# Interleaving the sorted-list scatters with the row reordering on the GpSimd queue

A Trainium2 kernel in raw Bass, reviewed for correctness before it was run.

## The reference

~~~python
import numpy as np
import jax
import jax.numpy as jnp
def _softmax(x, axis=-1):
    return jax.nn.softmax(x, axis=axis)
def _gelu(x):
    return jax.nn.gelu(x, approximate=True)
def _silu(x):
    return jax.nn.silu(x)
def _sigmoid(x):
    return jax.nn.sigmoid(x)
def _layernorm(x, axis=-1, eps=1e-5):
    m = jnp.mean(x, axis=axis, keepdims=True)
    v = jnp.var(x, axis=axis, keepdims=True)
    return (x - m) / jnp.sqrt(v + eps)
def _scatter_add(tgt, idx, src, axis=0):
    return tgt.at[idx].add(src)
def _segment_sum(src, seg, n):
    return jax.ops.segment_sum(src, seg, n)
kernel_name = 'mk_adj_preln_d2_adj_256_02dfce'
def setup_inputs(seed: int = 0):
    np.random.seed(seed)
    _w = jnp.asarray
    def _rec_inputs():
        import jax
        import jax.numpy as jnp
        _gk = jax.random.key(seed)
        x = -0.000929 + 1 * jax.random.normal(jax.random.fold_in(_gk, 1), (8192, 256), jnp.float32)
        _a = jax.random.bernoulli(jax.random.fold_in(_gk, 2), 0.000488281, (8192, 8192))
        _a = jnp.logical_or(_a, jnp.swapaxes(_a, -1, -2))
        _a = jnp.logical_or(_a, jnp.eye(8192, dtype=bool))
        adj = _a.astype(jnp.int32)
        return x, adj
    x, adj = _rec_inputs()
    def _L0_gnn_setup():
        import jax, jax.numpy as jnp
        import numpy as np
        NEG_INF = -1000000000.0
        LEAKY_SLOPE = 0.2
        key = jax.random.key(seed)
        k1, k2, k3, k4 = jax.random.split(key, 4)
        N, F_IN, F_OUT = (4096, 256, 256)
        h = jax.random.normal(k1, (N, F_IN), dtype=jnp.float32)
        adj = jax.random.randint(k2, (N, N), 0, 2, dtype=jnp.int32)
        W = jax.random.normal(k3, (F_IN, F_OUT), dtype=jnp.float32) / np.sqrt(F_IN)
        a = jax.random.normal(k4, (2 * F_OUT,), dtype=jnp.float32) / np.sqrt(2 * F_OUT)
        return {'h': h, 'adj': adj, 'W': W, 'a': a}
    _L0_gnn_all = _L0_gnn_setup()
    _L0_gnn_in = {k: v for k, v in _L0_gnn_all.items() if k in ('W', 'a', )}
    del _L0_gnn_all
    def _L1_gnn_setup():
        import jax, jax.numpy as jnp
        import numpy as np
        N, D = (8192, 256)
        NEG_BIG = -9000000000000000.0
        key = jax.random.key(seed)
        k1, k2, k3 = jax.random.split(key, 3)
        h = jax.random.normal(k1, (N, D), dtype=jnp.float32)
        adj = jax.random.randint(k2, (N, N), 0, 2, dtype=jnp.int32)
        bound = np.sqrt(6.0 / (2 * D + 1)).astype(np.float32)
        a = jax.random.uniform(k3, (2 * D, 1), dtype=jnp.float32, minval=-bound, maxval=bound)
        return {'h': h, 'adj': adj, 'a': a}
    _L1_gnn_all = _L1_gnn_setup()
    _L1_gnn_in = {k: v for k, v in _L1_gnn_all.items() if k in ('a', )}
    del _L1_gnn_all
    return {
        "x": x,
        "adj": adj,
        "L0_gnn_W": _L0_gnn_in["W"],
        "L0_gnn_a": _L0_gnn_in["a"],
        "L1_gnn_a": _L1_gnn_in["a"],
    }
def reference(x, adj, L0_gnn_W, L0_gnn_a, L1_gnn_a):
    import jax
    import jax.numpy as jnp
    def _L0_gnn_ref(h, adj, W, a):
        import jax, jax.numpy as jnp
        import numpy as np
        NEG_INF = -1000000000.0
        LEAKY_SLOPE = 0.2
        Wh = h @ W
        F_OUT = Wh.shape[1]
        e_left = Wh @ a[:F_OUT]
        e_right = Wh @ a[F_OUT:]
        e = e_left[:, None] + e_right[None, :]
        e = jnp.where(adj == 0, jnp.float32(NEG_INF), e)
        attention = jax.nn.softmax(e, axis=1)
        h_prime = attention @ Wh
        return jax.nn.leaky_relu(h_prime, negative_slope=LEAKY_SLOPE)
    def _L1_gnn_ref(h, adj, a):
        import jax, jax.numpy as jnp
        import numpy as np
        N, D = (8192, 256)
        NEG_BIG = -9000000000000000.0
        d = h.shape[1]
        h1 = h @ a[:d]
        h2 = h @ a[d:]
        e = jax.nn.leaky_relu(h1 + h2.T, negative_slope=0.01)
        attention = jnp.where(adj > 0, e, NEG_BIG)
        attention = jax.nn.softmax(attention, axis=1)
        return attention @ h
    h = jnp.maximum(_layernorm(x, axis=-1), 0.0)
    x = x + _L0_gnn_ref(h, adj, L0_gnn_W, L0_gnn_a)
    h = jnp.maximum(_layernorm(x, axis=-1), 0.0)
    x = x + _L1_gnn_ref(h, adj, L1_gnn_a)
    return x
_drawn_inputs = setup_inputs
def setup_inputs(seed=0):
    import zlib
    import numpy as np
    out = dict(_drawn_inputs(seed))
    spreads = {}
    factors = {}
    for name, (base, spread) in spreads.items():
        noise = np.random.default_rng([zlib.crc32(name.encode()), seed]).standard_normal(out[name].shape)
        drawn = base * np.exp(spread * noise) if base else spread * noise
        out[name] = jnp.asarray(drawn.astype(out[name].dtype))
    for name, factor in factors.items():
        out[name] = (out[name] * factor).astype(out[name].dtype)
    return out
~~~

## The kernel before

This version passed the check below.

Parts that the change does not touch are left out, as marked.

~~~python
import concourse.bass as bass
from concourse import mybir
from contextlib import ExitStack
import math
EDGE = 0.000488281
MOST = 24
ND = 20
def slot_counts(n, tiles, rows):
    p = 2 * EDGE - EDGE * EDGE
    chance = [math.exp(math.lgamma(n) - math.lgamma(k + 1) - math.lgamma(n - k) + k * math.log(p)
                       + (n - 1 - k) * math.log(1 - p)) for k in range(MOST)]
    counts = []
    for m in range(tiles):
        c = 1
        while c < MOST:
            above = max(0.0, 1.0 - math.fsum(chance[:c]))
            r = tiles * rows
            if r * above + 4 * math.sqrt(r * above * (1 - above)) + 1 <= rows * m:
                break
            c += 1
        counts.append(c)
    return counts
def two_layer_graph_attention(nc, x, adj, w0, a0, a1, pack_w, key_w, key_pos, ident, tri, caps, row_ids, out):
# ... lines 24 to 26 left out
    ALU = mybir.AluOpType
    ACT = mybir.ActivationFunctionType
    AX = mybir.AxisListType
    RMAX = bass.bass_isa.ReduceOp.max
    P = 128
    N, D = x.shape
    T = N // P
    EPS = 1e-5
    SLOPE0 = 0.2
    SLOPE1 = 0.01
    VS = 2048.0
    BITS = 16
    WPB = P // BITS
    HALF = BITS // 2
    PAIR = 0x0101
    ROW = D + 2
    DV = D + 1
    Q = 4
    QC = N // Q
    QB = QC // P
    XC = 8
    EDGES = [0, 2] + list(range(XC, N // P + 1, XC))
    NCH = len(EDGES) - 1
    TAKE = 24
    XB = 4
    LAG = 6
    UN = 4
    VU = 16
    NPK = 4
    PKL = 3
    NX = 4
    SP0 = ND
    NS = T - SP0
    assert NS % UN == 0 and UN == NX == NPK
    KW = 16
    KPB = P // KW
    NK = N // KW
    HK = NK // 2
    HT = 16
    KT = 2 * HT
    SLOTS = MOST
    DEG, OWN, H1S = SLOTS, SLOTS + 1, SLOTS + 2
    REC = SLOTS + 3
    KC = 20
    KC0 = 3
    NOTHING = -1e30
    SORT = NS + UN
    ROUNDS = 3
    pk_d = nc.dram_tensor("packed_adj", (T, P, T * WPB), u16).ap()
    x1_d = nc.dram_tensor("x_after_layer0", (T, P, D), f32).ap()
    h_d = nc.dram_tensor("h_of_layer1", (N + 1, ROW), f32).ap()
    rec_d = nc.dram_tensor("sorted_lists", (NS * P, REC), i32).ap()
    h1_d = nc.dram_tensor("h1_row", (T, P), f32).ap()
    x1s_d = nc.dram_tensor("x_after_layer0_sorted", (NS * P, D), f32).ap()
# ... lines 81 to 84 left out
    with outer:
        banks = outer.enter_context(nc.psum_tensor("banks", [P, 8, 512], f32))
        bank = [banks[:, i, :] for i in range(8)]
        h1all = outer.enter_context(nc.sbuf_tensor("h1all", [P, T], f32))
        h2all = outer.enter_context(nc.sbuf_tensor("h2all", [P, T], f32))
        rec = outer.enter_context(nc.sbuf_tensor("rec", [P, NS, REC], i32))
        rec_f = rec[:, :, :].bitcast(f32)
        capv = outer.enter_context(nc.sbuf_tensor("capv", [P, NS], f32))
        cnt = outer.enter_context(nc.sbuf_tensor("cnt", [P, NS], f32))
        full = outer.enter_context(nc.sbuf_tensor("full", [P, 4], f32))
        idf = outer.enter_context(nc.sbuf_tensor("idf", [P, P], f32))
        ctx = ExitStack()
        with ctx:
            def sb(name, shape, dt):
                return ctx.enter_context(nc.sbuf_tensor(name, shape, dt))
            def sem(name):
                return ctx.enter_context(nc.semaphore(name))
            SH = 4
            HV = sb("HV", [P, T + SH, ROW], f32)
            H = HV[:, SH:T + SH, :]
# ... lines 105 to 143 left out
            ki = tail[:, NK + UN * KT:NK + 2 * UN * KT].rearrange("p (u s) -> p u s", u=UN).bitcast(i32)
            ktop = sb("ktop", [P, UN, KT], f32)
            kb = sb("kb", [P, UN, KT], f32)
            kone = kraw.bitcast(f16)[:, 0:UN * ROUNDS * KT]\
                .rearrange("p (u s) -> p u s", u=UN)
            c24 = sb("c24", [P, UN, SLOTS], f32)
            kbase = ktop
            kc = sb("kc", [P, UN, ROUNDS, KT], f32)
            fl = sb("fl", [P, 4], f32)
            cnt8 = sb("cnt8", [P, UN], f32)
            trib = sb("trib", [P, 2 * P], f16)
            own = sb("own", [P, NS], i32)
            low = tail.bitcast(f16)
            over = low[:, 0:(KC + 1) * NS].rearrange("p (k m) -> p k m", k=KC + 1)
            scanb = low[:, (KC + 1) * NS:(2 * KC + 1) * NS].rearrange("p (k m) -> p k m", k=KC)
            scana = w_sb[:, :, :].rearrange("p c n -> p (c n)").bitcast(f16)[:, 0:KC * NS]\
                .rearrange("p (k m) -> p k m", k=KC)
            member = hT[:, :, :, :].rearrange("p b c n -> p (b c n)").bitcast(f16)[:, 0:KC * NS]\
                .rearrange("p (k m) -> p k m", k=KC)
            prod = tail[:, 0:KC * NS].rearrange("p (k m) -> p k m", k=KC)
            sums2 = sb("sums2", [P, 2, KC], f16)
            pbs = sb("pbs", [P, KC], f32)
            rsum = sb("rsum", [P, NS], f32)
            rank = sb("rank", [P, NS], i32)
            fence = sb("fence", [P, 2], f32)
            mv1 = sb("mv1", [P, 2], f32)
            h12 = sb("h12", [P, 2], f32)
            std1 = sb("std1", [P, 1], f32)
            rstd1 = sb("rstd1", [P, 1], f32)
            nmr1 = sb("nmr1", [P, 1], f32)
            pkps = [bank[0], bank[1]]
            acc = [bank[2], bank[3]]
            tps = [bank[4], bank[5]]
            wps = [bank[3], bank[6], bank[7]]
            kps = [bank[6], bank[7]]
            const_in = sem("const_in")
            w_in = sem("w_in")
            warm = sem("warm")
            x_in = [sem(f"x_in{i}") for i in range(XB)]
            adj_in = [sem(f"adj_in{i}") for i in range(Q)]
            xt_in = [sem(f"xt_in{i}") for i in range(NX)]
            ones_set = sem("ones_set")
            ucol_ready = sem("ucol_ready")
            st_ready = sem("st_ready")
            mv_ready = sem("mv_ready")
            std_ready = sem("std_ready")
            rstd_ready = sem("rstd_ready")
            nmr_ready = sem("nmr_ready")
            h_ready = sem("h_ready")
            hT_ready = sem("hT_ready")
            proj_ready = sem("proj_ready")
            wh_ready = sem("wh_ready")
            rmax_ready = sem("rmax_ready")
            M_ready = sem("M_ready")
            nM_ready = sem("nM_ready")
            p0_ready = sem("p0_ready")
            p0s_ready = sem("p0s_ready")
            vhi_ready = sem("vhi_ready")
            v0_ready = sem("v0_ready")
            conv_done = sem("conv_done")
            quarters_seen = sem("quarters_seen")
            quarters_due = sem("quarters_due")
            masks_due = sem("masks_due")
            keys_due = sem("keys_due")
            pack_done = sem("pack_done")
            pk_ready = sem("pk_ready")
            pk_out = [sem(f"pk_out{i}") for i in range(NPK)]
            adjT_ready = sem("adjT_ready")
            acc_ready = sem("acc_ready")
            rden_ready = sem("rden_ready")
            tr_ready = sem("tr_ready")
            ysb_ready = sem("ysb_ready")
            lr_ready = sem("lr_ready")
            x1_ready = sem("x1_ready")
            st1_ready = sem("st1_ready")
            mv1_ready = sem("mv1_ready")
            std1_ready = sem("std1_ready")
            rstd1_ready = sem("rstd1_ready")
            nmr1_ready = sem("nmr1_ready")
            hh_ready = sem("hh_ready")
            h12_ready = sem("h12_ready")
            h12_kept = sem("h12_kept")
            keys_ps = sem("keys_ps")
            top_ready = sem("top_ready")
            keys_used = sem("keys_used")
            dec_ready = sem("dec_ready")
            c24_ready = sem("c24_ready")
            dummy_set = sem("dummy_set")
            dummy_out = sem("dummy_out")
            hh_ones = sem("hh_ones")
            sort_ready = sem("sort_ready")
            totals_ready = sem("totals_ready")
            rank_ps = sem("rank_ps")
            rank_ready = sem("rank_ready")
            scattered = sem("scattered")
            rec_in = sem("rec_in")
            x1_out = [sem(f"x1_out{i}") for i in range(NX)]
            xs_in = [sem(f"xs_in{i}") for i in range(SH)]
            xs_out = [sem(f"xs_out{i}") for i in range(SH)]
            hh_out = [sem(f"hh_out{i}") for i in range(NX)]
            block = ctx.enter_context(nc.Block())
            SPARSE, DENSE = SP0, -NS
            CONVERTS = list(range(T - 2 * Q * 4 - 4, T - 4, 4))
            PACKS = {CONVERTS[Q - 1] + 2: 0, CONVERTS[2 * Q - 1] + 2: 1}
            UNPACKS = {CONVERTS[Q - 1] + 3: 0, CONVERTS[2 * Q - 1] + 3: 1}
            def offset(t):
                return SPARSE if t < NS else DENSE
            @block.sync
            def _(sp):
                def load_chunk(c):
                    if c >= XB:
                        sp.wait_ge(x_in[c % XB], c // XB * 16)
                    sp.dma_start(H[:, EDGES[c]:EDGES[c + 1], 0:D],
                                 x_v[:, EDGES[c]:EDGES[c + 1], :]).then_inc(x_in[c % XB], 16)
                load_chunk(0)
                sp.dma_start(w_sb[:, :, 1:DV], w0.rearrange("(c p) n -> p c n", p=P)).then_inc(w_in, 16)
                sp.dma_start(arow, a0[D:2 * D].rearrange("(o n) -> o n", o=1)
                             .partition_broadcast(P)).then_inc(w_in, 16)
                sp.dma_start(idf[:, :], ident).then_inc(w_in, 16)
                for c in range(1, NCH):
                    load_chunk(c)
                sp.dma_start(a1row[:, :, :], a1.rearrange("(o s n) b -> o s (n b)", o=1, s=2)
                             .partition_broadcast(P)).then_inc(const_in, 16)
                sp.dma_start(packw[:, :], pack_w).then_inc(const_in, 16)
                sp.dma_start(keyw[:, :], key_w).then_inc(const_in, 16)
                sp.dma_start(keypos[:, :], key_pos.rearrange("(o n) -> o n", o=1)).then_inc(const_in, 16)
                sp.dma_start(trib[:, :], tri).then_inc(const_in, 16)
                sp.dma_start(capv[:, :], caps.rearrange("(o n) -> o n", o=1).partition_broadcast(P))\
                    .then_inc(const_in, 16)
                sp.dma_start(own[:, :], row_ids).then_inc(const_in, 16)
                sp.wait_ge(dummy_set, 2)
                sp.dma_start(h_d[0:1, :], hh[0:1, 0, :]).then_inc(dummy_out, 16)
                sp.wait_ge(hh_ones, 1)
                def load(t, off, first):
                    for q in range(Q):
                        if not first:
                            sp.wait_ge(conv_done, t * Q - Q + q + 1)
                        sp.dma_start(adj_i[:, q, :], adj_v[bass.ds(t + off, 1), :, q * QC:(q + 1) * QC]
                                     .rearrange("o p n -> p (o n)")).then_inc(adj_in[q], 16)
                def load_x(t, off, b, first):
                    if not first:
                        sp.wait_ge(x1_ready, t - NX + 1)
                    sp.dma_start(xt[:, b, :], x_v[:, bass.ds(t + off, 1), :]
                                 .rearrange("p o d -> p (o d)")).then_inc(xt_in[b], 16)
                def store_words(t, off, pb):
                    sp.wait_ge(pk_ready, t + 1)
                    sp.dma_start(pk_d[bass.ds(t + off, 1), :, :].rearrange("o p n -> p (o n)"),
                                 pk[:, pb, :]).then_inc(pk_out[pb], 16)
                def store(t, off, b):
                    sp.wait_ge(x1_ready, t + 1)
                    sp.dma_start(x1_d[bass.ds(t + off, 1), :, :].rearrange("o p n -> p (o n)"),
                                 x1[:, b, :]).then_inc(x1_out[b], 16)
                    sp.wait_ge(h12_kept, 3 * t + 3)
                    sp.dma_start(h_d[bass.ds((t + off) * P + 1, P), :], hh[:, b, :]).then_inc(hh_out[b], 16)
                def whole(t):
                    load(t, offset(t), t == 0)
                    load_x(t, offset(t), t % NX, t < NX)
                    if t >= PKL:
                        store_words(t - PKL, offset(t - PKL), (t - PKL) % NPK)
                    if t >= LAG:
                        store(t - LAG, offset(t - LAG), (t - LAG) % NX)
                def steps(k, off):
                    for j in range(UN):
                        t = k * UN + j
                        load(t, off, False)
                        load_x(t, off, j % NX, False)
                        store_words(t - PKL, off, (j - PKL) % NPK)
                        store(t - LAG, off, (j - LAG) % NX)
                for t in range(2 * UN):
                    whole(t)
                with sp.Fori(2, NS // UN) as k:
                    steps(k, SPARSE)
                for t in range(NS, NS + 2 * UN):
                    whole(t)
                with sp.Fori(NS // UN + 2, T // UN) as k:
                    steps(k, DENSE)
                sp.wait_ge(scattered, 16 * NS)
                sp.dma_start(rec[:, :, :], rec_d.rearrange("(m p) c -> p m c", p=P)).then_inc(rec_in, 16)
                for t in range(T - PKL, T):
                    store_words(t, DENSE, t % NPK)
                for t in range(T - LAG, T):
                    store(t, DENSE, t % NX)
                sp.wait_ge(rec_in, 16)
                for b in range(NPK):
                    sp.wait_ge(pk_out[b], 16 * (T // NPK))
                for b in range(NX):
                    sp.wait_ge(x1_out[b], 16 * (T // NX))
                    sp.wait_ge(hh_out[b], 16 * (T // NX))
            @block.gpsimd
            def _(pool):
                nc.gpsimd.memset(eps[:, :], EPS).then_inc(ones_set, 1)
                nc.gpsimd.memset(hh[0:1, 0, 0:DV], 0.0).then_inc(dummy_set, 1)
                nc.gpsimd.memset(hh[0:1, 0, DV:ROW], NOTHING).then_inc(dummy_set, 1)
                nc.gpsimd.memset(HV[:, SH:T + SH, D:ROW], 1.0).then_inc(ones_set, 1)
                nc.gpsimd.memset(ones[:, :], 1.0).then_inc(ones_set, 1)
                pool.wait_ge(dummy_out, 16)
                nc.gpsimd.memset(hh[:, :, D:DV], 1.0).then_inc(hh_ones, 1)
                pool.wait_ge(rmax_ready, 1)
                nc.gpsimd.partition_all_reduce(Mb[:, :], rmax[:, :], P, RMAX).then_inc(M_ready, 1)
                pool.wait_ge(rank_ready, 1)
                for m in range(NS):
                    pool.indirect_dma_start(rec_d, bass.IndirectOffsetOnAxis(ap=rank[:, m:m + 1], axis=0),
                                            rec[:, m, :], None).then_inc(scattered, 16)
                for b in range(NX):
                    pool.wait_ge(x1_out[b], 16 * (NS // NX))
                def order_rows(m):
                    pool.wait_ge(xs_in[m % SH], 16 * (m // SH + 1))
                    pool.indirect_dma_start(x1s_d, bass.IndirectOffsetOnAxis(ap=rank[:, m:m + 1], axis=0),
                                            HV[:, T + m % SH, 0:D], None).then_inc(xs_out[m % SH], 16)
                for m in range(NS):
                    if m >= SH:
                        pool.wait_ge(xs_out[m % SH], 16 * (m // SH))
                    pool.dma_start(HV[:, T + m % SH, 0:D], x1_d[SP0 + m, :, :]).then_inc(xs_in[m % SH], 16)
                    if m >= 2:
                        order_rows(m - 2)
                order_rows(NS - 2)
                order_rows(NS - 1)
                for i in range(SH):
                    pool.wait_ge(xs_out[i], 16 * (NS // SH))
            @block.scalar
            def _(act):
                def convert(t, b, qs, first):
                    for q in qs:
                        act.wait_ge(adj_in[q], (t + 1) * 16)
                        if not first and q == qs[0]:
                            act.wait_ge(pack_done, t - 1)
                        act.sem_inc(quarters_seen, 1)
                        nc.scalar.activation(adj_f[:, b, q * QC:(q + 1) * QC], adj_i[:, q, :],
                                             ACT.Copy, saturate=False).then_inc(conv_done, 1)
                def roots(c):
                    act.wait_ge(mv_ready, EDGES[c + 1])
                    nc.scalar.activation(std[:, EDGES[c]:EDGES[c + 1]], mv[:, EDGES[c]:EDGES[c + 1], 1],
                                         ACT.Sqrt, bias=eps[:, :]).then_inc(std_ready, 1)
                def copy_hT(t):
                    act.wait_ge(tr_ready, t + 1)
                    if t >= 2:
                        act.wait_ge(proj_ready, t - 1)
                    nc.scalar.activation(hT[:, t % 2, :, :].rearrange("p c n -> p (c n)"),
                                         tps[t % 2][:, 0:D], ACT.Copy).then_inc(hT_ready, 1)
                def relus(c):
                    act.wait_ge(nmr_ready, c + 1)
                    for t in range(EDGES[c], EDGES[c + 1]):
                        nc.scalar.activation(H[:, t, 0:D], H[:, t, 0:D], ACT.Relu,
                                             scale=rstd[:, t:t + 1],
                                             bias=nmr[:, t:t + 1]).then_inc(h_ready, 1)
                        if t >= 2:
                            copy_hT(t - 2)
                        if t in CONVERTS:
                            k = CONVERTS.index(t)
                            convert(k // Q, k // Q, [k % Q], True)
                act.wait_ge(ones_set, 1)
                nc.scalar.activation(std1[:, :], eps[:, :], ACT.Sqrt, bias=eps[:, :]).then_inc(warm, 1)
                roots(0)
                relus(0)
                roots(1)
                for c in range(2, NCH):
                    roots(c)
                    if c == NCH - 1:
                        act.wait_ge(warm, 1)
                        nc.scalar.activation(std1[:, :], eps[:, :], ACT.Exp).then_inc(warm, 1)
                    relus(c - 1)
                relus(NCH - 1)
                copy_hT(T - 2)
                copy_hT(T - 1)
                act.wait_ge(wh_ready, T)
                act.wait_ge(nM_ready, 1)
                nc.scalar.activation(p0[:, :], scores, ACT.Exp, bias=nM[:, :]).then_inc(p0_ready, 1)
                act.wait_ge(p0s_ready, 1)
                def weigh(t, first):
                    if not first:
                        act.wait_ge(v0_ready, t - SH + 1)
                    nc.scalar.activation(V0[:, t, 0, 0:DV], H[:, t, 0:DV], ACT.Copy,
                                         scale=p0s[:, bass.ds(t, 1)]).then_inc(vhi_ready, 1)
                for t in range(SH):
                    weigh(t, True)
                for t in range(SH, VU):
                    weigh(t, False)
                with act.Fori(1, T // VU) as k:
                    for j in range(VU):
                        weigh(k * VU + j, False)
                def finish(t, b):
                    act.wait_ge(mv1_ready, t + 1)
                    nc.scalar.activation(std1[:, :], mv1[:, 1:2], ACT.Sqrt, bias=eps[:, :])\
                        .then_inc(std1_ready, 1)
                    act.wait_ge(nmr1_ready, t + 1)
                    nc.scalar.activation(hh[:, b, 0:D], x1[:, b, :], ACT.Relu, scale=rstd1[:, :],
                                         bias=nmr1[:, :]).then_inc(hh_ready, 1)
                def copy_sums(t, b):
                    act.wait_ge(rden_ready, t + 1)
                    if t is not 0:
                        act.wait_ge(lr_ready, t)
                    nc.scalar.activation(ysb[:, :], acc[b][:, 0:D], ACT.Copy, scale=rden[:, b:b + 1])\
                        .then_inc(ysb_ready, 1)
                def step(t, j, reuse, t_has_tail=True):
                    convert(t + 2, j % 2, range(0, Q // 2), False)
                    if t_has_tail:
                        copy_sums(t - 1, (j - 1) % 2)
                    convert(t + 2, j % 2, range(Q // 2, Q), False)
                    if t_has_tail:
                        if reuse is not None:
                            act.wait_ge(hh_out[(j - 1) % NX], reuse)
                        finish(t - 1, (j - 1) % NX)
                step(0, 0, None, t_has_tail=False)
                act.wait_ge(hh_ones, 1)
                for t in range(1, 2 * NX):
                    step(t, t % NX, 16 if t > NX else None)
                with act.Fori(2, T // NX - 1) as k:
                    for j in range(NX):
                        step(k * NX + j, j, k * 16 - 16 if j == 0 else k * 16)
                last = T // NX - 1
                for j in range(NX):
                    t = last * NX + j
                    if t + 2 < T:
                        step(t, j, 16 * (last - 1) if j == 0 else 16 * last)
                    else:
                        copy_sums(t - 1, (j - 1) % 2)
                        act.wait_ge(hh_out[(j - 1) % NX], 16 * last)
                        finish(t - 1, (j - 1) % NX)
                copy_sums(T - 1, 1)
                act.wait_ge(hh_out[NX - 1], 16 * last)
                finish(T - 1, NX - 1)
            @block.vector
            def _(dve):
                def score_columns():
                    dve.wait_ge(w_in, 16 * 3)
                    for c in range(2):
                        nc.vector.tensor_tensor_reduce(out=junk[:, :], in0=w_sb[:, c, 1:DV], in1=arow,
                                                       scale=1.0, scalar=0.0, op0=ALU.mult, op1=ALU.add,
                                                       accum_out=w_sb[:, c, 0:1]).then_inc(ucol_ready, 1)
                        dve.wait_ge(ucol_ready, c + 1)
                def take_wh(t):
                    dve.wait_ge(proj_ready, t + 1)
                    at = (SH + t) * ROW
                    nc.vector.tensor_copy(HVf[:, at - 1:at + D], wps[t % 3][:, 0:DV]).then_inc(wh_ready, 1)
                def statistics(c):
                    dve.wait_ge(x_in[c % XB], 16 * (c // XB + 1))
                    if c:
                        dve.wait_ge(mv_ready, EDGES[c])
                    for t in range(EDGES[c], EDGES[c + 1]):
                        nc.vector.bn_stats(st[:, t % XC, :], H[:, t, 0:D]).then_inc(st_ready, 1)
                        if t >= TAKE:
                            take_wh(t - TAKE)
                    for t in range(EDGES[c], EDGES[c + 1]):
                        dve.wait_ge(st_ready, t + 1)
                        nc.vector.bn_aggr(mv[:, t, :], st[:, t % XC, :]).then_inc(mv_ready, 1)
                def scales(c):
                    cs = slice(EDGES[c], EDGES[c + 1])
                    dve.wait_ge(std_ready, c + 1)
                    nc.vector.reciprocal(rstd[:, cs], std[:, cs]).then_inc(rstd_ready, 1)
                    dve.wait_ge(mv_ready, EDGES[c + 1])
                    dve.wait_ge(rstd_ready, c + 1)
                    nc.vector.scalar_tensor_tensor(nmr[:, cs], mv[:, cs, 0], -1.0, rstd[:, cs],
                                                   ALU.mult, ALU.mult).then_inc(nmr_ready, 1)
                statistics(0)
                scales(0)
                score_columns()
                statistics(1)
                scales(1)
                dve.wait_ge(ones_set, 3)
                for c in range(2, NCH):
                    statistics(c)
                    if c > 2:
                        scales(c - 1)
                def take_packed(t, b, pb, reuse):
                    dve.wait_ge(pack_done, t + 1)
                    if reuse is not None:
                        dve.wait_ge(pk_out[pb], reuse)
                    nc.vector.tensor_copy(pk[:, pb, :], pkps[b][:, :]).then_inc(pk_ready, 1)
                    dve.wait_ge(pk_ready, t + 1)
                    words = pk[:, pb, :].rearrange("p (t w) -> p t w", w=WPB)
                    for k in range(HALF):
                        dst = adjT[:, b, :, k * WPB:(k + 1) * WPB]
                        if k <= 6:
                            i = nc.vector.tensor_scalar(dst, words, PAIR << k, 6 - k, ALU.bitwise_and,
                                                        ALU.logical_shift_left)
                        else:
                            i = nc.vector.tensor_scalar(dst, words, PAIR << k, k - 6, ALU.bitwise_and,
                                                        ALU.logical_shift_right)
                    i.then_inc(adjT_ready, 1)
                for t in range(T - TAKE, T - TAKE + XC - 2):
                    take_wh(t)
                    if t in UNPACKS:
                        take_packed(UNPACKS[t], UNPACKS[t], UNPACKS[t], None)
                scales(NCH - 1)
                for t in range(T - TAKE + XC - 2, T):
                    take_wh(t)
                    if t in UNPACKS:
                        take_packed(UNPACKS[t], UNPACKS[t], UNPACKS[t], None)
                dve.wait_ge(wh_ready, T)
                nc.vector.reduce_max(rmax[:, :], scores, AX.X).then_inc(rmax_ready, 1)
                nc.vector.memset(full[:, :], 0.0)
                nc.vector.memset(fl[:, :], 0.0)
                dve.wait_ge(M_ready, 1)
                nc.vector.tensor_scalar(nM[:, :], Mb[:, :], -1.0, None, ALU.mult).then_inc(nM_ready, 1)
                dve.wait_ge(p0_ready, 1)
                nc.vector.tensor_scalar(p0s[:, :], p0[:, :], VS, None, ALU.mult).then_inc(p0s_ready, 1)
                with dve.Fori(0, T // VU) as k:
                    for j in range(VU):
                        t = k * VU + j
                        dve.wait_ge(vhi_ready, t + 1)
                        nc.vector.scalar_tensor_tensor(V0[:, t, 1, 0:DV], H[:, t, 0:DV],
                                                       p0s[:, bass.ds(t, 1)], V0[:, t, 0, 0:DV],
                                                       ALU.mult, ALU.subtract).then_inc(v0_ready, 1)
                def normalise(t, b):
                    dve.wait_ge(acc_ready, t + 1)
                    nc.vector.reciprocal(rden[:, b:b + 1], acc[b][:, D:DV]).then_inc(rden_ready, 1)
                def keep_dots(t, off, b):
                    nc.vector.tensor_copy(h1all[:, bass.ds(t + off, 1)], h12[:, 0:1]).then_inc(h12_kept, 1)
                    nc.vector.tensor_copy(h2all[:, bass.ds(t + off, 1)], h12[:, 1:2]).then_inc(h12_kept, 1)
                    nc.vector.tensor_copy(hh[:, b, DV:ROW], h12[:, 1:2]).then_inc(h12_kept, 1)
                def finish(t, b, n_in, reuse, kept, off):
                    dve.wait_ge(ysb_ready, t + 1)
                    nc.vector.scalar_tensor_tensor(lr[:, :], ysb[:, :], SLOPE0, ysb[:, :], ALU.mult,
                                                   ALU.max).then_inc(lr_ready, 1)
                    dve.wait_ge(lr_ready, t + 1)
                    dve.wait_ge(xt_in[b], n_in)
                    if reuse is not None:
                        dve.wait_ge(x1_out[b], reuse)
                    nc.vector.tensor_tensor(x1[:, b, :], lr[:, :], xt[:, b, :], ALU.add)\
                        .then_inc(x1_ready, 1)
# ... lines 564 to 605 left out
                BITS_OPS = 10 + 5 * ROUNDS
                PER = BITS_OPS + 1
# ... lines 608 to 684 left out
                SCAN = [1 << i for i in range((NS - 1).bit_length())]
# ... lines 686 to 838 left out
        G = 4
        NG = T // G
        NGD = SP0 // G
        GC = G * P
        CB = 4
        NC = T // CB
        C = NGD * NC
        HS = 4
        UB = 2
        NU = NC // UB
        HB = CB // 2
        RB = 4
        BIG = 2.0 ** 100
        BS = 6
        NBUF = 4
        LEAD = 3
        FIRST = 1.35
        OUT_LAG = 5
        NOUT = 4
# ... lines 858 to 880 left out
        with ctx:
            def sb(name, shape, dt):
                return ctx.enter_context(nc.sbuf_tensor(name, shape, dt))
            def sem(name):
                return ctx.enter_context(nc.semaphore(name))
# ... lines 886 to 1042 left out
            @block.gpsimd
            def _(pool):
                pool.wait_ge(mx_ready, 1)
                nc.gpsimd.partition_all_reduce(red[:, :], red_in[:, :], P, RMAX).then_inc(M_all, 1)
                def scatter(m):
                    pool.wait_ge(so_ready, m + 1)
                    pool.indirect_dma_start(
                        out, bass.IndirectOffsetOnAxis(ap=rec[:, m, OWN:OWN + 1], axis=0),
                        sout[:, m % NOUT, :], None).then_inc(so_out[m % NOUT], 16)
                done = 0
                for k, (m, s0, s1) in enumerate(batch):
                    if k >= NBUF:
                        pool.wait_ge(row_added, begin[k - NBUF + 1])
                    for s in range(s0, s1):
                        pool.indirect_dma_start(
                            gat[:, k % NBUF, s - s0, :], None, h_d,
                            bass.IndirectOffsetOnAxis(ap=rec[:, m, s:s + 1], axis=0))\
# ... lines 1060 to 1396 left out
_INS = ['x', 'adj', 'L0_gnn_W', 'L0_gnn_a', 'L1_gnn_a']
def kernel(**inputs):
# ... lines 1399 to 1404 left out
    def add(name, a):
        arrays[name] = a
        args.append(nc.dram_tensor(name, a.shape, _mybir.dt.from_np(a.dtype), kind="ExternalInput").ap())
# ... lines 1408 to 1422 left out
    out = nc.dram_tensor("out", inputs["x"].shape, _mybir.dt.float32, kind="ExternalOutput").ap()
# ... lines 1424 to 1427 left out
~~~

## The change

After the sort, GpSimd scatters 44 tiles of list records to `rec_d` and reorders 44 tiles of layer-0 output from `x1_d` into `x1s_d` through four staging slots of `HV`. The change merges the two passes into one loop, so a tile's load, its list scatter and the row scatter of two tiles earlier overlap. Each load waits only for its own tile's store instead of for all 44 stores. A rolling wait on `scattered` keeps the number of list scatters in flight small.

~~~diff
--- before.py
+++ after.py
@@ -340,22 +340,23 @@
                 nc.gpsimd.memset(hh[:, :, D:DV], 1.0).then_inc(hh_ones, 1)
                 pool.wait_ge(rmax_ready, 1)
                 nc.gpsimd.partition_all_reduce(Mb[:, :], rmax[:, :], P, RMAX).then_inc(M_ready, 1)
                 pool.wait_ge(rank_ready, 1)
-                for m in range(NS):
+                def order_lists(m):
                     pool.indirect_dma_start(rec_d, bass.IndirectOffsetOnAxis(ap=rank[:, m:m + 1], axis=0),
                                             rec[:, m, :], None).then_inc(scattered, 16)
-                for b in range(NX):
-                    pool.wait_ge(x1_out[b], 16 * (NS // NX))
                 def order_rows(m):
                     pool.wait_ge(xs_in[m % SH], 16 * (m // SH + 1))
                     pool.indirect_dma_start(x1s_d, bass.IndirectOffsetOnAxis(ap=rank[:, m:m + 1], axis=0),
                                             HV[:, T + m % SH, 0:D], None).then_inc(xs_out[m % SH], 16)
                 for m in range(NS):
                     if m >= SH:
                         pool.wait_ge(xs_out[m % SH], 16 * (m // SH))
+                    pool.wait_ge(x1_out[m % NX], 16 * (m // NX + 1))
                     pool.dma_start(HV[:, T + m % SH, 0:D], x1_d[SP0 + m, :, :]).then_inc(xs_in[m % SH], 16)
+                    order_lists(m)
                     if m >= 2:
+                        pool.wait_ge(scattered, 16 * m)
                         order_rows(m - 2)
                 order_rows(NS - 2)
                 order_rows(NS - 1)
                 for i in range(SH):
~~~

## The check

The check is the build for the chip, then a run in the instruction-level simulator with its race detector on. The run must end, and the outputs must be finite and agree with the reference within bounds. The ways it can end:

A. it passes
B. a data race: two accesses to the same memory (SBUF, PSUM or DRAM) that nothing orders, a PSUM bank conflict among them
C. a semaphore race: a wait that different increments can meet, or an increment or clear that is not ordered with a wait and can change what the wait sees
D. deadlock or hang: instructions wait on each other for ever, whether the build finds the cycle, the simulator stops, or the run times out
E. NaN or inf turns up in an output or on the way
F. wrong values: finite, but they differ from the reference by more than the check allows
G. a read of memory that was never written or still holds another tile's data, or an access out of bounds
H. the build refuses the kernel: no space, an operand or instruction that the hardware rules do not allow, or a check of the builder such as low-precision accumulation
I. the chip stops the program with an error

## The review, before the run

Numbers: T = 64, ND = SP0 = 20, NS = 44, NX = SH = 4.

**x1_d stores before the staging loads.** SP stores sparse tile t to `x1_d[SP0 + t]` and increments `x1_out[t % NX]`. The new wait is `x1_out[m % NX] >= 16 * (m // NX + 1)`, which is the completion of exactly tile m's store. DVE waits `x1_out[b]` before it rewrites `x1[:, b, :]`, so each of these semaphores has one DMA in flight. For m = 40..43 the value is 176, the same as the old wait. Stores of later tiles touch other rows. Safe.

**HV staging slots.** The load of m waits `xs_out[m % SH] >= 16 * (m // SH)`, so the scatter of m-4 has finished reading the slot. `order_rows` waits `xs_in[m % SH]` at its own trip. Both have one DMA outstanding per semaphore. `HV[:, T..T+3]` holds the last four tiles of H. Their last readers as H are the V0 passes, which precede `rank_ready` on DVE and, through `vhi_ready`, on ACT; DVE's later uses of these bytes as `tail`, the sort's `prod` among them, precede `rank_ready` too. Safe and unchanged.

**rec, rank, rec_d, x1s_d.** The scatters still follow `rank_ready`. SP reloads `rec` only after `sp.wait_ge(scattered, 16 * NS)`, which is 704, the sum of all 44 increments. That wait is unambiguous. Scatters to `rec_d` were already concurrent in the passing version. The two scatter streams have different destinations.

**Deadlock.** GpSimd's list scatters now depend on `x1_out`, and SP later waits on `scattered`. SP issues the store of tile 43 in `whole(49)`, well before that wait, and the store needs nothing from GpSimd's new loop. There is no cycle.

**The throttle on `scattered`.** This is the place that deserves the least trust. Trip m runs `order_lists(m)`, which adds 16 on completion, and then `pool.wait_ge(scattered, 16 * m)`. By then m+1 scatters have been issued, worth 16(m+1), and the wait asks for one scatter less.

At m = 2, three DMAs may be in flight, with 48 to come, and the wait asks for 32. Scatters 0 and 1 can meet it, or 0 and 2, or 1 and 2, or 11+11+10 from partial completions. At m = 3, even taking 0 and 1 as landed, scatters 2 and 3 compete to supply the last 16 of 48. The same holds up to m = 43, where 688 is awaited out of a possible 704.

Nothing orders the completion of scatter m with this wait, because it was issued just before it on the same semaphore. One queue does not settle it. The Trainium skill's DMA: Bandwidth & Descriptors page says up to 16 engines post +1 independently, and that two DMAs in flight on one semaphore can satisfy a wait meant for the first.

The rest of the kernel avoids this pattern. `load_chunk` waits `x_in[c % XB]` before using that semaphore again, although its destinations in H never repeat. That wait serves only to keep increments unambiguous. `xs_in`, `xs_out`, `x1_out`, `pk_out` and `hh_out` are all one per slot. Previously `scattered` had a single wait, for its full total.

No data depends on the throttle: `order_rows(m - 2)` is guarded by `xs_in`, and `rec` by the full count. Values would therefore stay right, but a detector that checks semaphore waits should object at m = 2. Moving the wait ahead of `order_lists(m)`, or giving each slot its own semaphore, would remove the ambiguity. Dropping the wait would too. The version passes only if the detector treats completions on GpSimd's queue as ordered.

**Shapes, dtypes and numerics.** Access patterns, index columns and arithmetic are untouched.

Chances: A 22%, B 4%, C 68%, D 2%, E 0.5%, F 1%, G 1%, H 1%, I 0.5%.

Forecast: C.

## The result

The version failed with a semaphore race.

~~~text
SemaphoreRace: Pool (I-976) waits for semaphore $171 scattered >= 32, which can be met by Pool (I-964) (incremented it to 16), Pool (I-969) (incremented it to 32) and also by Pool (I-969) (incremented it to 32), Pool (I-974) (incremented it to 48): on hardware the wait may pass after either.
~~~

## The repair

A later version passed the same check. Against the failing version:

~~~diff
--- before.py
+++ after.py
@@ -229,19 +229,19 @@
             dec_ready = sem("dec_ready")
             c24_ready = sem("c24_ready")
             dummy_set = sem("dummy_set")
             dummy_out = sem("dummy_out")
             hh_ones = sem("hh_ones")
             sort_ready = sem("sort_ready")
             totals_ready = sem("totals_ready")
             rank_ps = sem("rank_ps")
             rank_ready = sem("rank_ready")
-            scattered = sem("scattered")
+            scattered = [sem(f"scattered{i}") for i in range(UN)]
             rec_in = sem("rec_in")
             x1_out = [sem(f"x1_out{i}") for i in range(NX)]
             xs_in = [sem(f"xs_in{i}") for i in range(SH)]
             xs_out = [sem(f"xs_out{i}") for i in range(SH)]
             hh_out = [sem(f"hh_out{i}") for i in range(NX)]
             block = ctx.enter_context(nc.Block())
             SPARSE, DENSE = SP0, -NS
             CONVERTS = list(range(T - 2 * Q * 4 - 4, T - 4, 4))
             PACKS = {CONVERTS[Q - 1] + 2: 0, CONVERTS[2 * Q - 1] + 2: 1}
@@ -311,19 +311,20 @@
                         store(t - LAG, off, (j - LAG) % NX)
                 for t in range(2 * UN):
                     whole(t)
                 with sp.Fori(2, NS // UN) as k:
                     steps(k, SPARSE)
                 for t in range(NS, NS + 2 * UN):
                     whole(t)
                 with sp.Fori(NS // UN + 2, T // UN) as k:
                     steps(k, DENSE)
-                sp.wait_ge(scattered, 16 * NS)
+                for i in range(UN):
+                    sp.wait_ge(scattered[i], 16 * (NS // UN))
                 sp.dma_start(rec[:, :, :], rec_d.rearrange("(m p) c -> p m c", p=P)).then_inc(rec_in, 16)
                 for t in range(T - PKL, T):
                     store_words(t, DENSE, t % NPK)
                 for t in range(T - LAG, T):
                     store(t, DENSE, t % NX)
                 sp.wait_ge(rec_in, 16)
                 for b in range(NPK):
                     sp.wait_ge(pk_out[b], 16 * (T // NPK))
                 for b in range(NX):
@@ -337,31 +338,31 @@
                 nc.gpsimd.memset(HV[:, SH:T + SH, D:ROW], 1.0).then_inc(ones_set, 1)
                 nc.gpsimd.memset(ones[:, :], 1.0).then_inc(ones_set, 1)
                 pool.wait_ge(dummy_out, 16)
                 nc.gpsimd.memset(hh[:, :, D:DV], 1.0).then_inc(hh_ones, 1)
                 pool.wait_ge(rmax_ready, 1)
                 nc.gpsimd.partition_all_reduce(Mb[:, :], rmax[:, :], P, RMAX).then_inc(M_ready, 1)
                 pool.wait_ge(rank_ready, 1)
                 def order_lists(m):
                     pool.indirect_dma_start(rec_d, bass.IndirectOffsetOnAxis(ap=rank[:, m:m + 1], axis=0),
-                                            rec[:, m, :], None).then_inc(scattered, 16)
+                                            rec[:, m, :], None).then_inc(scattered[m % UN], 16)
                 def order_rows(m):
                     pool.wait_ge(xs_in[m % SH], 16 * (m // SH + 1))
                     pool.indirect_dma_start(x1s_d, bass.IndirectOffsetOnAxis(ap=rank[:, m:m + 1], axis=0),
                                             HV[:, T + m % SH, 0:D], None).then_inc(xs_out[m % SH], 16)
                 for m in range(NS):
                     if m >= SH:
                         pool.wait_ge(xs_out[m % SH], 16 * (m // SH))
                     pool.wait_ge(x1_out[m % NX], 16 * (m // NX + 1))
                     pool.dma_start(HV[:, T + m % SH, 0:D], x1_d[SP0 + m, :, :]).then_inc(xs_in[m % SH], 16)
                     order_lists(m)
                     if m >= 2:
-                        pool.wait_ge(scattered, 16 * m)
+                        pool.wait_ge(scattered[(m - 2) % UN], 16 * ((m - 2) // UN + 1))
                         order_rows(m - 2)
                 order_rows(NS - 2)
                 order_rows(NS - 1)
                 for i in range(SH):
                     pool.wait_ge(xs_out[i], 16 * (NS // SH))
             @block.scalar
             def _(act):
                 def convert(t, b, qs, first):
                     for q in qs:
~~~

## Why

**The fault.** One semaphore counts all the list scatters. `order_lists(m)` ends in `.then_inc(scattered, 16)`. The new throttle, `pool.wait_ge(scattered, 16 * m)`, stands after `order_lists(m)` in the same trip. When trip m reaches the wait, scatters 0 to m have been issued, worth 16 * (m + 1). The wait asks for one scatter less and cannot say which one may be missing.

**From the code to the message.** The wait sits under `if m >= 2`, so its first trip is m = 2 and its first value is 32, the value in the message. Three scatters precede it: trips 0, 1 and 2. The message numbers them by the counts they reach: I-964 to 16, I-969 to 32, I-974 to 48.

No wait on `scattered` stands between them, so all three may be in flight at I-976. Scatters 0 and 1 can supply the 32, and so can scatters 1 and 2. These are the two sets the tool prints.

By the same arithmetic, each later trip asks for 16m out of 16(m + 1), up to 688 of 704 at m = 43. The run reports only the first case.

**What the old code did.** The earlier version issued all 44 scatters on this semaphore without complaint. Its only wait shown was SP's `sp.wait_ge(scattered, 16 * NS)`. That is the full total of 704, which only all 44 together can reach. So sharing the semaphore was accepted while the one wait asked for everything. The partial wait, with a scatter beyond it already in flight, made the trouble.

**The repair.** Three lines work together:

- `scattered = [sem(f"scattered{i}") for i in range(UN)]` makes four semaphores.
- `.then_inc(scattered[m % UN], 16)` sends each scatter to its slot.
- `pool.wait_ge(scattered[(m - 2) % UN], 16 * ((m - 2) // UN + 1))` waits for scatter m - 2 itself.

At m = 2 slot 0 holds only scatter 0, and the wait asks for 16. Scatters 1 and 2 count on slots 1 and 2. The next user of slot (m - 2) % 4 is scatter m + 2, issued two trips after the wait. So each wait asks for everything issued on its slot so far, and each slot has at most one scatter in flight.

SP's loop follows from the split: each slot gets 44 / 4 = 11 scatters, so `16 * (NS // UN)` = 176 is again the full total.

This cures the ambiguity, because each wait in the loop now names a definite scatter. It also loosens the throttle. The old value needed the worth of m scatters, leaving at most one scatter's worth of increments outstanding. The new one may leave m - 1 and m outstanding.

The repair leaves the merged loop, the `x1_out` waits and the staging loads as they were, and that version passes. None of them is a fault by itself; the fault is the partial wait on the shared semaphore after the next issue.

**Not settled.** In the lines shown, no access needs the throttle: `order_rows(m - 2)` reads `HV` and `rank`, behind its own `xs_in` wait. Whether the throttle is needed at all, for instance for queue capacity, is open. Dropping it, or moving it ahead of `order_lists(m)`, where 16 * m is the full total issued, should also remove the message; not run.

## On a chip

The early pass is possible on a chip: the Trainium skill's page "DMA: Bandwidth & Descriptors" states that two DMAs in flight on one semaphore can let a wait pass before the earlier one has fully landed. In the code shown it would only loosen the throttle, since `order_rows` is guarded by `xs_in` and SP reloads `rec` only after the full 704, so wrong values are not expected. No chip run is shown.

## The review in hindsight

The review was right, and it named the trip. The deciding step was to set what had been issued against what was awaited: "By then m+1 scatters have been issued, worth 16(m+1), and the wait asks for one scatter less." It then placed the first objection at m = 2 with value 32, as the tool did.

It kept two questions apart: whether any data depends on the wait, and whether the wait is unambiguous. The first answer, that no data does, did not lead it to forecast a pass. The contrast with the per-slot semaphores `xs_in`, `xs_out` and `x1_out`, and with the earlier full-total wait, supported the choice.

Of the remedies it listed, one semaphore per slot is what the repair uses. The other two were not run. It leaves 22% on a pass, for the possibility that completions on one queue count as ordered; the run shows that the check does not treat them so.

## What to carry to other kernels

When a wait is added on a semaphore that several DMAs increment, count what has been issued by the line where the wait stands. If more than the awaited value has been issued, and no earlier wait pins down which DMAs have landed, the wait is ambiguous even when they share one queue. A semaphore that was safe to share under one wait for its full total becomes ambiguous when a partial wait is placed after the next issue. Give each in-flight slot its own semaphore and wait for the full count issued on it before issuing on it again, and do this even for a wait that only throttles.
